# A change to a kernel

A Trainium2 kernel in Tile for eight cores. Each change is traced through the code before it is run; then its result is given, and at the end why.

## The inputs

From the reference program:

~~~python
kernel_name = 'mk_seq_postln_d2_jaxref_r8_9a316b'
~~~

The reference program's inputs, by name, type and shape, before any split over the cores:

~~~text
L0_attn_x: bfloat16 [16, 256, 128]
L0_attn_q_w: bfloat16 [16, 64, 128]
L0_attn_q_b: bfloat16 [16, 1, 64]
L0_attn_k_w: bfloat16 [16, 64, 128]
L0_attn_k_b: bfloat16 [16, 1, 64]
L0_attn_v_w: bfloat16 [16, 64, 128]
L0_attn_v_b: bfloat16 [16, 1, 64]
L0_attn_l_w: bfloat16 [128, 1024]
L0_attn_l_b: bfloat16 [1, 128]
L0_ffn_gate_w: bfloat16 [64, 128]
L0_ffn_gate_bias: bfloat16 [64]
L0_ffn_Wg: bfloat16 [64, 88, 128]
L0_ffn_Wu: bfloat16 [64, 88, 128]
L0_ffn_Wd: bfloat16 [64, 128, 88]
L0_ffn_Sg: bfloat16 [176, 128]
L0_ffn_Su: bfloat16 [176, 128]
L0_ffn_Sd: bfloat16 [128, 176]
L1_attn_wq: bfloat16 [128, 128]
L1_attn_bq: bfloat16 [128]
L1_attn_wk: bfloat16 [128, 128]
L1_attn_bk: bfloat16 [128]
L1_attn_wv: bfloat16 [128, 128]
L1_attn_bv: bfloat16 [128]
L1_attn_wo: bfloat16 [128, 128]
L1_attn_bo: bfloat16 [128]
L1_attn_rot_cos: bfloat16 [512, 4]
L1_attn_rot_sin: bfloat16 [512, 4]
L1_ffn_CB: bfloat16 [128, 128]
L1_ffn_SCB: bfloat16 [128]
L1_ffn_bias: bfloat16 [128]
~~~

## The kernel

This version passes the check below.

~~~python
import contextlib
import numpy as np
import ml_dtypes
import concourse.bass as bass
from concourse import mybir
BF = mybir.dt.bfloat16
F32 = mybir.dt.float32
AF = mybir.ActivationFunctionType
OP = mybir.AluOpType
AX = mybir.AxisListType
def input_shard_spec():
    return {"L0_attn_x": (("core_a", "core_b", "hbm"), None, None)}
def _consts():
    ident = np.eye(128, dtype=np.float32)
    sel = np.zeros((128, 4, 128), np.float32)
    for eg in range(4):
        for p in range(128):
            sel[eg * 16 + p // 8, eg, p] = 1.0
    p = np.arange(128)
    kmask = np.zeros((128, 64), np.float32)
    kmask[:] = (((p % 32) // 8)[:, None] == (np.arange(64) // 16)[None, :])
    vmask = np.zeros((128, 32), np.float32)
    vmask[:] = (((p % 64) // 16)[:, None] == (np.arange(32) // 8)[None, :])
    rep8 = (np.arange(128)[None, :] % 8 == p[:, None]).astype(np.float32)
    hsel = ((p % 32)[:, None] == ((p % 64) // 16)[None, :]).astype(np.float32)
    cen = np.eye(128, dtype=np.float32) - 1.0 / 128.0
    return np.concatenate([ident, sel.reshape(128, 512), kmask, vmask, rep8, cen, hsel], axis=1)
def kernel(tc, ins, outs):
    nc = tc.nc
    out = outs[0]
    PE, DVE, ACT, POOL, SP = nc.tensor, nc.vector, nc.scalar, nc.gpsimd, nc.sync
    cst_d = nc.inline_tensor(_consts().astype(ml_dtypes.bfloat16), name="cst_bf")
    id32_d = nc.inline_tensor(np.eye(128, dtype=np.float32), name="cst_id32")
    with (
        tc.sbuf_pool(name="w", bufs=1) as W,
        tc.sbuf_pool(name="work", bufs=2) as S,
        tc.psum_pool(name="ps", bufs=4) as PS,
        tc.psum_pool(name="pm", bufs=2) as PM,
        tc.psum_pool(name="pacc", bufs=2) as PA,
        contextlib.ExitStack() as stack,
        tc.manual_schedule(),
    ):
        def wt(shape, name, d=BF):
            return W.tile(shape, d, name=name)
        def mm(name="mm", d=F32):
            return PM.tile([128, 2048 // (4 if d == F32 else 2)], d, name=name, tag="mm")
        def sb(name="s"):
            return PS.tile([128, 512], F32, name=name, tag="s")
        x_d = ins["L0_attn_x"]
        xT = wt([128, 512], "xT")
        wkT = wt([128, 1024], "wkT")
        wqT = wt([128, 1024], "wqT")
        wvT = wt([128, 1024], "wvT")
        kb = wt([128, 8], "kb")
        vb = wt([128, 1024], "vb")
        cst = wt([128, 128 + 512 + 64 + 32 + 128 + 128 + 128], "cst")
        ident = cst[:, 0:128]
        sel = cst[:, 128:640].rearrange("p (g q) -> p g q", g=4)
        kmask = cst[:, 640:704]
        vmask = cst[:, 704:736]
        rep8 = cst[:, 736:864]
        cen = cst[:, 864:992]
        hsel = cst[:, 992:1120]
        id32 = wt([128, 128], "id32", F32)
        xtok = wt([128, 4, 128], "xtok")
        def hpd(k):
            return ins[k][:, :, :].rearrange("h p d -> (h p) d")
        def bload(eng, key, n, name, pool=None):
            t = (pool or wt)([128, n], name)
            eng.dma_start(out=t[:], in_=ins[key][:, :].flatten().partition_broadcast(128)
                          if len(ins[key].shape) == 2 else ins[key][:].partition_broadcast(128))
            return t
        wdn = [wt([128, 16, 88], f"wdn{g}") for g in range(4)]
        lwT = wt([128, 8, 128], "lwT")
        gwT = wt([128, 64], "gwT")
        sgT = wt([128, 176], "sgT")
        suT = wt([128, 176], "suT")
        wgT = [wt([128, 128, 11], f"wgT{g}") for g in range(4)]
        wuT = [wt([128, 128, 11], f"wuT{g}") for g in range(4)]
        sdn = wt([128, 176], "sdn")
        def load_wdn(g):
            SP.dma_start(out=wdn[g][:], in_=ins["L0_ffn_Wd"][g * 16:(g + 1) * 16].rearrange("e h i -> h e i"))
        idb = wt([128, 128], "idb")
        ACT.dma_start(
            out=xtok[:].rearrange("p (b i) d -> p b (i d)", b=2),
            in_=x_d[:, :, :].rearrange("b (p i) d -> p b (i d)", i=2))
        ACT.dma_start(out=idb[:], in_=cst_d[:, 0:128])
        POOL.dma_start(out=kb[:], in_=ins["L0_attn_k_b"][:, :, :].flatten().rearrange("(a q) -> q a", q=128))
        mhalf = wt([128, 2], "mhalf", F32)
        POOL.memset(mhalf[:], -0.5)
        SP.dma_start_transpose(wkT[:], hpd("L0_attn_k_w"))
        SP.dma_start_transpose(wqT[:], hpd("L0_attn_q_w"))
        SP.dma_start_transpose(wvT[:], hpd("L0_attn_v_w"))
        SP.dma_start(out=vb[:], in_=ins["L0_attn_v_b"][:, :, :].flatten().partition_broadcast(128))
        lb = bload(POOL, "L0_attn_l_b", 128, "lb")
        POOL.dma_start(out=id32[:], in_=id32_d[:, :])
        gb = bload(POOL, "L0_ffn_gate_bias", 64, "gb")
        SP.dma_start(out=cst[:], in_=cst_d[:, :])
        load_wdn(0)
        SP.dma_start_transpose(lwT[:], ins["L0_attn_l_w"][:, :])
        SP.dma_start_transpose(gwT[:], ins["L0_ffn_gate_w"][:, :])
        SP.dma_start_transpose(sgT[:], ins["L0_ffn_Sg"][:, :])
        SP.dma_start_transpose(suT[:], ins["L0_ffn_Su"][:, :])
        SP.dma_start(out=sdn[:], in_=ins["L0_ffn_Sd"][:, :])
        for g in range(4):
            SP.dma_start_transpose(wgT[g][:].rearrange("d p a -> d (p a)"),
                                   ins["L0_ffn_Wg"][g * 16:(g + 1) * 16].rearrange("e i d -> (e i) d"))
            SP.dma_start_transpose(wuT[g][:].rearrange("d p a -> d (p a)"),
                                   ins["L0_ffn_Wu"][g * 16:(g + 1) * 16].rearrange("e i d -> (e i) d"))
            if g < 3:
                load_wdn(g + 1)
        sq = {}
        for k in ("wk", "wq", "wv", "wo"):
            sq[k] = wt([128, 128], k + "T1")
            SP.dma_start_transpose(sq[k][:], ins["L1_attn_" + k][:, :])
        cbT0 = wt([128, 128], "cbT0")
        SP.dma_start_transpose(cbT0[:], ins["L1_ffn_CB"][:, :])
        for b in range(2):
            xp = mm("xp", BF)
            for i in range(2):
                PE.transpose(xp[:, i * 128:(i + 1) * 128], xtok[:, 2 * b + i, :], idb[:])
            DVE.tensor_copy(xT[:, b * 256:(b + 1) * 256].rearrange("d (p i) -> d i p", i=2),
                            xp[:, :256].rearrange("d (i p) -> d i p", i=2))
        gbh = wt([128, 64], "gbh", F32)
        POOL.tensor_scalar(gbh[:], gb[:], 0.5, None, op0=OP.add)
        xr = wt([128, 4, 128], "xr", F32)
        POOL.tensor_tensor(xr[:], xtok[:], lb[:].unsqueeze(1).to_broadcast([128, 4, 128]), op=OP.add)
        dmy = wt([128, 1], "dmy", F32)
        wdT = [wt([128, 11, 128], f"wdT{g}") for g in range(4)]
        sdT = wt([128, 2, 128], "sdT")
        def prep_wd(k):
            tp = mm("wdp", BF)
            if k == 6:
                for s in range(2):
                    PE.transpose(tp[:88, s * 128:(s + 1) * 128], sdn[:, s * 88:(s + 1) * 88], ident)
                DVE.tensor_copy(sdT[:88].rearrange("p s h -> p (s h)"), tp[:88, :256])
                return
            idx = list(range(k * 8, min(k * 8 + 8, 44)))
            for n, t in enumerate(idx):
                g, a = divmod(t, 11)
                PE.transpose(tp[:, n * 128:(n + 1) * 128],
                             wdn[g][:].rearrange("h e i -> h (e i)")[:, a:1408:11], ident)
            n0 = 0
            while n0 < len(idx):
                g, a = divmod(idx[n0], 11)
                n1 = n0
                while n1 < len(idx) and idx[n1] // 11 == g:
                    n1 += 1
                DVE.tensor_copy(wdT[g][:, a:a + n1 - n0, :],
                                tp[:, n0 * 128:n1 * 128].rearrange("p (a h) -> p a h", h=128))
                n0 = n1
        P1 = {}
        def load_l1():
            P1["bo"] = bload(SP, "L1_attn_bo", 128, "bo")
            P1["scb"] = bload(SP, "L1_ffn_SCB", 128, "scb")
            P1["fb"] = bload(SP, "L1_ffn_bias", 128, "fb")
            P1["bocol"] = wt([128, 1], "bocol")
            SP.dma_start(out=P1["bocol"][:], in_=ins["L1_attn_bo"][:].unsqueeze(1))
            P1["won"] = wt([128, 128], "won")
            SP.dma_start(out=P1["won"][:], in_=ins["L1_attn_wo"][:, :])
            bvr = P1["bvr"] = wt([128, 64], "bvr")
            r8 = P1["r8"] = wt([8, 34], "r8")
            SP.dma_start(out=r8[:, 0:16], in_=ins["L1_attn_bq"][:].rearrange("(c d) -> d c", d=8))
            SP.dma_start(out=r8[:, 16:32], in_=ins["L1_attn_bk"][:].rearrange("(c d) -> d c", d=8))
            for two in range(2):
                SP.dma_start(out=r8[two:8:2, 32:33], in_=ins["L1_attn_rot_cos"][256].unsqueeze(1))
                SP.dma_start(out=r8[two:8:2, 33:34], in_=ins["L1_attn_rot_sin"][256].unsqueeze(1))
            for half in range(2):
                SP.dma_start(
                    out=bvr[half * 64:(half + 1) * 64, :].rearrange("p (j d) -> p j d", d=8),
                    in_=ins["L1_attn_bv"][:].rearrange("(j c d) -> c j d", c=2, d=8)[half].partition_broadcast(64))
            csd = P1["csd"] = wt([128, 8], "csd")
            SP.dma_start(out=csd[:, 0:4], in_=ins["L1_attn_rot_cos"][256].partition_broadcast(128))
            SP.dma_start(out=csd[:, 4:8], in_=ins["L1_attn_rot_sin"][256].partition_broadcast(128))
        load_l1()
        wks = wt([128, 16, 4, 8], "wks")
        wqs = wt([128, 16, 4, 8], "wqs")
        MB = wt([128, 16, 64], "MB")
        cbT = wt([128, 128], "cbT")
        W2 = wt([128, 128], "W2")
        WO2 = wt([128, 128], "WO2")
        eps = wt([128, 1], "eps", F32)
        POOL.memset(eps[:], 1e-5)
        r8s = wt([128, 34], "r8s", F32)
        bqr = r8s[:, 0:16]
        def prep_l1():
            sq2 = wt([128, 8], "sq2", F32)
            csd = P1["csd"]
            POOL.tensor_tensor(sq2[:], csd[:], csd[:], op=OP.mult)
            c2 = wt([128, 4], "c2", F32)
            POOL.tensor_tensor(c2[:], sq2[:, 0:4], sq2[:, 4:8], op=OP.add)
            kscale = wt([128, 4], "kscale", F32)
            POOL.tensor_scalar(kscale[:], c2[:], float(1.0 / np.sqrt(8.0)), None, op0=OP.mult)
            wk_sc = wt([128, 128], "wk_sc")
            POOL.tensor_tensor(
                wk_sc[:].rearrange("m (c k two) -> m c k two", c=16, two=2),
                sq["wk"][:].rearrange("m (c k two) -> m c k two", c=16, two=2),
                kscale[:].unsqueeze(1).unsqueeze(3).to_broadcast([128, 16, 4, 2]), op=OP.mult)
            POOL.tensor_copy(wks[:], wk_sc[:].rearrange("m (c d) -> m c d", d=8).unsqueeze(2).to_broadcast([128, 16, 4, 8]))
            POOL.tensor_copy(wqs[:], sq["wq"][:].rearrange("m (c d) -> m c d", d=8).unsqueeze(2).to_broadcast([128, 16, 4, 8]))
            r8p = mm("r8p")
            PE.matmul(r8p[:, :34], rep8[:8], P1["r8"][:], start=True, stop=True)
            DVE.tensor_copy(r8s[:], r8p[:, :34])
            cq2 = wt([128, 2], "cq2", F32)
            POOL.tensor_tensor(cq2[:], r8s[:, 32:34], r8s[:, 32:34], op=OP.mult)
            krow = wt([128, 1], "krow", F32)
            POOL.tensor_tensor(krow[:], cq2[:, 0:1], cq2[:, 1:2], op=OP.add)
            bks = wt([128, 16], "bks", F32)
            POOL.tensor_scalar(bks[:], r8s[:, 16:32], krow[:], float(1.0 / np.sqrt(8.0)), op0=OP.mult, op1=OP.mult)
            POOL.tensor_tensor(MB[:], kmask.unsqueeze(1).to_broadcast([128, 16, 64]),
                               bks[:].unsqueeze(2).to_broadcast([128, 16, 64]), op=OP.mult)
            sc127 = wt([128, 128], "sc127", F32)
            POOL.tensor_scalar(sc127[:], P1["scb"][:], 1.0 / 127.0, None, op0=OP.mult)
            POOL.tensor_tensor(cbT[:], cbT0[:], sc127[:], op=OP.mult)
        def prep_w2():
            wp = mm("wp")
            PE.matmul(wp[:, :128], cen, cbT[:], start=True, stop=False)
            PE.matmul(wp[:, :128], cen, ident, start=False, stop=True)
            ACT.activation(W2[:], wp[:, :128], AF.Copy)
            wp2 = mm("wp2")
            PE.matmul(wp2[:, :128], P1["won"][:], W2[:], start=True, stop=True)
            ACT.activation(WO2[:], wp2[:, :128], AF.Copy)
        def layernorm(zp, res, y):
            z = S.tile([128, 2, 128], F32, name="z")
            DVE.tensor_tensor(z[:], zp, res, op=OP.add)
            st = S.tile([128, 2, 6], F32, name="st")
            mv = S.tile([128, 2, 2], F32, name="mv")
            for i in range(2):
                DVE.bn_stats(st[:, i, :], z[:, i, :])
            for i in range(2):
                DVE.bn_aggr(mv[:, i, :], st[:, i, :])
            ve = S.tile([128, 2], F32, name="ve")
            POOL.tensor_scalar(ve[:], mv[:, :, 1], 1e-5, None, op0=OP.add)
            rs = S.tile([128, 2], F32, name="rs")
            POOL.tensor_tensor(rs[:], ve[:], mhalf[:], op=OP.pow)
            for i in range(2):
                DVE.tensor_scalar(y[:, i, :], z[:, i, :], mv[:, i, 0:1], rs[:, i:i + 1],
                                  op0=OP.subtract, op1=OP.mult)
        every = wt([128, 2, 8, 256], "every")
        mine = wt([128, 2, 256], "mine")
        ccs = []
        col = contextlib.ExitStack()
        def enter_collective():
            ccs.append(col.enter_context(
                tc.collective(replica_groups=[list(range(8))], shared_outs=[every[:]], sems=2)))
        DEN_LO, DEN_HI = 1.0e-15, 1.0e25
        N_OK = 128 * 576
        ok = wt([128, 576], "ok")
        den0s = wt([128, 64], "den0s", F32)
        ones = wt([128, 1], "ones")
        POOL.memset(ones[:], 1.0)
        total = wt([1, 1], "total", F32)
        total_i = wt([1, 1], "total_i", mybir.dt.int32)
        def in_range(eng, flag, v, lo, hi):
            n = flag.shape[1]
            le = S.tile([128, n], BF, name=f"le{n}")
            eng.tensor_scalar(le[:], v, hi, None, op0=OP.is_le)
            if eng is DVE:
                DVE.scalar_tensor_tensor(flag, v, lo, le[:], op0=OP.is_ge, op1=OP.mult)
            else:
                ge = S.tile([128, n], BF, name=f"ge{n}")
                eng.tensor_scalar(ge[:], v, lo, None, op0=OP.is_ge)
                eng.tensor_tensor(flag, ge[:], le[:], op=OP.mult)
        def count_ok():
            cp = mm("count")
            PE.matmul(cp[:1, 0:256], ones[:], ok[:, 64:320], start=True, stop=False)
            PE.matmul(cp[:1, 0:256], ones[:], ok[:, 320:576], start=False, stop=False)
            PE.matmul(cp[:1, 0:64], ones[:], ok[:, 0:64], start=False, stop=True)
            junk = S.tile([1, 256], F32, name="junk")
            ACT.activation(junk[:], cp[:1, 0:256], AF.Copy, accum_out=total[:])
            POOL.tensor_copy(total_i[:], total[:])
        def forward(safe):
            def prep(f, *a):
                if not safe:
                    f(*a)
            l0 = contextlib.ExitStack()
            W0 = l0.enter_context(tc.sbuf_pool(name="l0", bufs=1))
            def w0(shape, name, d=BF):
                return W0.tile(shape, d, name=name)
            NEG, POS = -1.0e30, 1.0e30
            gsx = wt([128, 4, 12], "gsx", F32)
            POOL.memset(gsx[:], NEG)
            V = w0([128, 4, 1024], "V")
            qT = w0([128, 8, 512], "qT")
            kT = w0([128, 8, 512], "kT")
            den0 = wt([128, 2, 8, 2, 2], "den0", F32)
            rden0 = wt([128, 2, 8, 2, 2], "rden0", F32)
            ctxT = w0([128, 8, 512], "ctxT")
            x1 = wt([128, 4, 128], "x1", F32)
            x1T = wt([128, 512], "x1T")
            x1Tl = wt([128, 512], "x1Tl")
            def proj_qk(hp):
                kp = mm()
                PE.matmul(kp[:], wkT[:, hp * 128:(hp + 1) * 128], xT[:], start=True, stop=True)
                DVE.tensor_scalar(kT[:, hp, :], kp[:], kb[:, hp:hp + 1], None, op0=OP.add)
                qp = mm()
                PE.matmul(qp[:], wqT[:, hp * 128:(hp + 1) * 128], xT[:], start=True, stop=True)
                if hp < 2 or hp % 2:
                    ACT.activation(qT[:, hp, :], qp[:], AF.Copy)
                else:
                    DVE.tensor_copy(qT[:, hp, :], qp[:])
            def proj_v(tt, half):
                vp = mm()
                PE.matmul(vp[:], xT[:, tt * 128:(tt + 1) * 128], wvT[:, half * 512:(half + 1) * 512], start=True, stop=True)
                DVE.tensor_tensor(V[:, tt, half * 512:(half + 1) * 512], vp[:], vb[:, half * 512:(half + 1) * 512], op=OP.add)
            def scores(b, hp):
                E = W0.tile([128, 2, 2, 256], BF, name="E", bufs=6)
                sps = [sb("s0"), sb("s1")]
                for kt in range(2):
                    for hl in range(2):
                        r = slice(hl * 64, hl * 64 + 64)
                        c0 = b * 256 + kt * 128
                        PE.matmul(sps[hl][:, kt * 256:(kt + 1) * 256], kT[r, hp, c0:c0 + 128],
                                  qT[r, hp, b * 256:(b + 1) * 256], start=True, stop=True)
                if safe:
                    mx = W0.tile([128, 2, 2], F32, name="mx", bufs=2)
                    nmx = W0.tile([128, 2, 2], F32, name="nmx", bufs=2)
                    for hl in range(2):
                        DVE.tensor_reduce(mx[:, hl], sps[hl][:].rearrange("p (k q) -> p k q", k=2), axis=AX.X, op=OP.max)
                    DVE.tensor_scalar(nmx[:], mx[:], -0.125, None, op0=OP.mult)
                for hl in range(2):
                    for kt in range(2):
                        ACT.activation(E[:, hl, kt, :], sps[hl][:, kt * 256:(kt + 1) * 256], AF.Exp,
                                       bias=nmx[:, hl, kt:kt + 1] if safe else 0.0,
                                       scale=0.125, accum_out=den0[:, b, hp, kt, hl:hl + 1])
                return E
            cps = {}
            def scale_v(b, hp):
                DVE.reciprocal(rden0[:, b, hp], den0[:, b, hp])
                vs = W0.tile([128, 2, 2, 64], BF, name="vs", bufs=5)
                POOL.tensor_tensor(
                    vs[:], V[:, 2 * b:2 * b + 2, hp * 128:(hp + 1) * 128].rearrange("p k (h e) -> p k h e", h=2),
                    rden0[:, b, hp].unsqueeze(3).to_broadcast([128, 2, 2, 64]), op=OP.mult)
                return vs
            def ctx(b, hp, E, vs):
                if hp % 2 == 0:
                    cps[b] = PA.tile([128, 512], F32, name="cp", tag="acc")
                cp = cps[b]
                for kt in range(2):
                    for hl in range(2):
                        PE.matmul(cp[hl * 64:hl * 64 + 64, (hp % 2) * 256:(hp % 2) * 256 + 256], vs[:, kt, hl, :],
                                  E[:, hl, kt, :], start=(kt == 0), stop=(kt == 1))
                if hp % 2 == 1:
                    DVE.tensor_copy(ctxT[:, hp - 1:hp + 1, b * 256:(b + 1) * 256],
                                    cp[:].rearrange("p (h q) -> p h q", h=2))
            def oproj(b):
                yp = mm("yp")
                for i in range(2):
                    for hp in range(8):
                        PE.matmul(yp[:, i * 128:(i + 1) * 128], ctxT[:, hp, b * 256 + i:(b + 1) * 256:2], lwT[:, hp, :],
                                  start=(hp == 0), stop=(hp == 7))
                layernorm(yp[:, :256].rearrange("p (i d) -> p i d", i=2), xr[:, 2 * b:2 * b + 2, :], x1[:, 2 * b:2 * b + 2, :])
            def x1_t(b):
                tp = mm("tp")
                for i in range(2):
                    PE.transpose(tp[:, i * 128:(i + 1) * 128], x1[:, 2 * b + i, :], id32[:])
                cs = slice(b * 256, (b + 1) * 256)
                ACT.activation(x1T[:, cs], tp[:, :256], AF.Copy)
                DVE.tensor_tensor(x1Tl[:, cs], tp[:, :256], x1T[:, cs], op=OP.subtract)
            def half_tile(n, b):
                R, wg, wu, _ = weights(n)
                gu = sb("gu")
                cs = slice(b * 256, (b + 1) * 256)
                PE.matmul(gu[:R, 0:256], wg, x1T[:, cs], start=True, stop=True)
                PE.matmul(gu[:R, 256:512], wu, x1T[:, cs], start=True, stop=True)
                if b == 0:
                    live[n] = (S.tile([128, 512], BF, name="A0", bufs=HALF), S.tile([128, 512], BF, name="U0", bufs=HALF))
                A, U = live[n]
                ACT.activation(A[:R, cs], gu[:R, 0:256], AF.Silu)
                ACT.activation(U[:R, cs], gu[:R, 256:512], AF.Copy)
            tiles = [("s", s) for s in range(2)] + [(g, a) for g in range(4) for a in range(11)]
            NT, EARLY, HALF = len(tiles), 14, 8
            live = {}
            def weights(n):
                g, a = tiles[n]
                if g == "s":
                    return 88, sgT[:, a * 88:(a + 1) * 88], suT[:, a * 88:(a + 1) * 88], sdT[:88, a, :]
                return 128, wgT[g][:, :, a], wuT[g][:, :, a], wdT[g][:, a, :]
            steps = [(b, hp) for b in range(2) for hp in range(8)]
            extra = {0: [lambda: proj_v(0, 0), lambda: proj_v(1, 0)],
                     2: [lambda: proj_v(0, 1)], 3: [lambda: proj_v(1, 1)],
                     5: [lambda: proj_v(2, 0)], 6: [lambda: proj_v(3, 0)], 7: [lambda: prep(prep_wd, 0)],
                     8: [lambda: proj_v(2, 1), lambda: proj_v(3, 1)], 9: [lambda: prep(prep_wd, 1)], 10: [lambda: prep(prep_wd, 2)],
                     11: [lambda: prep(prep_wd, 3), lambda: prep(prep_wd, 6)],
                     12: [lambda: oproj(0)], 13: [lambda: prep(prep_wd, 4)], 14: [lambda: x1_t(0), lambda: prep(prep_wd, 5)]}
            pend, pend2 = [], []
            proj_qk(0)
            for n, (b, hp) in enumerate(steps):
                pend.append((b, hp, scores(b, hp)))
                if n == 0:
                    proj_qk(1)
                if b == 0 and hp + 2 < 8:
                    proj_qk(hp + 2)
                if len(pend) > 1:
                    pb, ph, E = pend.pop(0)
                    pend2.append((pb, ph, E, scale_v(pb, ph)))
                for f in extra.get(n, []):
                    f()
                if len(pend2) > 2:
                    ctx(*pend2.pop(0))
            pb, ph, E = pend.pop(0)
            pend2.append((pb, ph, E, scale_v(pb, ph)))
            half_tile(0, 0)
            half_tile(1, 0)
            ctx(*pend2.pop(0))
            half_tile(2, 0)
            ctx(*pend2.pop(0))
            half_tile(3, 0)
            ctx(*pend2.pop(0))
            half_tile(4, 0)
            oproj(1)
            for n in range(5, HALF):
                half_tile(n, 0)
            x1_t(1)
            prep(prep_l1)
            DVE.tensor_copy(den0s[:], den0[:].rearrange("p b h k l -> p (b h k l)"))
            lg = mm("lg")
            for tt in range(4):
                cs = slice(tt * 128, (tt + 1) * 128)
                PE.matmul(lg[:, tt * 64:(tt + 1) * 64], x1T[:, cs], gwT[:], start=True, stop=False)
                PE.matmul(lg[:, tt * 64:(tt + 1) * 64], x1Tl[:, cs], gwT[:], start=False, stop=True)
            th = wt([128, 256], "th", F32)
            ACT.activation(th[:], lg[:, :256], AF.Tanh, scale=0.5)
            sc = wt([128, 4, 64], "sc", F32)
            scc = wt([128, 4, 64], "scc", F32)
            DVE.scalar_tensor_tensor(scc[:], th[:].rearrange("p (a e) -> p a e", a=4), 0.5,
                                     gbh[:].unsqueeze(1).to_broadcast([128, 4, 64]), op0=OP.mult, op1=OP.add)
            DVE.tensor_scalar(sc[:].rearrange("p a e -> p (a e)"), th[:], 0.5, 0.5, op0=OP.mult, op1=OP.add)
            g3 = scc[:].rearrange("p a (g e) -> p (a g) e", e=8)
            hi = wt([128, 32, 4], "hi", F32)
            lo = wt([128, 32, 4], "lo", F32)
            DVE.tensor_tensor(hi[:], g3[:, :, 0:4], g3[:, :, 4:8], op=OP.max)
            DVE.tensor_tensor(lo[:], g3[:, :, 0:4], g3[:, :, 4:8], op=OP.min)
            for n in (2, 1):
                nh = wt([128, 32, n], f"hi{n}", F32)
                nl = wt([128, 32, n], f"lo{n}", F32)
                na = wt([128, 32, n], f"la{n}", F32)
                DVE.tensor_tensor(na[:], hi[:, :, 0:n], hi[:, :, n:2 * n], op=OP.min)
                DVE.tensor_tensor(nl[:], lo[:, :, 0:n], lo[:, :, n:2 * n], op=OP.max)
                DVE.tensor_tensor(nl[:], nl[:], na[:], op=OP.max)
                DVE.tensor_tensor(nh[:], hi[:, :, 0:n], hi[:, :, n:2 * n], op=OP.max)
                hi, lo = nh, nl
            DVE.tensor_tensor(gsx[:, :, 0:8], hi[:].rearrange("p (a g) o -> p a (g o)", a=4),
                              lo[:].rearrange("p (a g) o -> p a (g o)", a=4), op=OP.add)
            g8 = wt([128, 4, 8], "g8", F32)
            grep = wt([128, 4, 12], "grep", F32)
            for tt in range(4):
                DVE.max(g8[:, tt, :], gsx[:, tt, 0:8])
            DVE.memset(g8[:, :, 4:8], NEG)
            for tt in range(4):
                DVE.match_replace(grep[:, tt, :], g8[:, tt, :], gsx[:, tt, :], POS)
            gm = wt([128, 4, 8], "gm", F32)
            DVE.tensor_scalar(gm[:], grep[:, :, 0:8], 1.0e29, None, op0=OP.is_ge)
            msk = wt([128, 4, 64], "msk", F32)
            DVE.tensor_tensor(msk[:].rearrange("p a (g e) -> p (a g) e", e=8), g3,
                              gm[:].rearrange("p a g -> p (a g)").unsqueeze(2).to_broadcast([128, 32, 8]), op=OP.mult)
            e8 = wt([128, 4, 8], "e8", F32)
            rep = wt([128, 4, 64], "rep", F32)
            sw = wt([128, 4, 64], "sw", F32)
            swn = wt([128, 4], "swn", F32)
            for tt in range(4):
                DVE.max(e8[:, tt, :], msk[:, tt, :])
            for tt in range(4):
                DVE.match_replace(rep[:, tt, :], e8[:, tt, :], msk[:, tt, :], POS)
            for tt in range(4):
                DVE.scalar_tensor_tensor(sw[:, tt, :], rep[:, tt, :], 1.0e29, sc[:, tt, :], op0=OP.is_ge, op1=OP.mult,
                                         accum_out=swn[:, tt:tt + 1])
            swe = wt([128, 4], "swe", F32)
            DVE.tensor_scalar(swe[:], swn[:], 1e-20, None, op0=OP.add)
            swr = wt([128, 4], "swr", F32)
            DVE.reciprocal(swr[:], swe[:])
            rw = wt([128, 4, 64], "rw")
            for tt in range(4):
                DVE.tensor_scalar(rw[:, tt, :], sw[:, tt, :], swr[:, tt:tt + 1], 2.5, op0=OP.mult, op1=OP.mult)
            def rw_t():
                rwp = mm("rwp", BF)
                for tt in range(4):
                    PE.transpose(rwp[:64, tt * 128:(tt + 1) * 128], rw[:, tt, :], ident)
                DVE.tensor_copy(rwT[:], rwp[:64, :512])
            def rw_bcast(g):
                bp = mm("bp")
                PE.matmul(bp[:], sel[:64, g, :], rwT[:], start=True, stop=True)
                if g:
                    ACT.activation(rwb[g][:], bp[:], AF.Copy)
                else:
                    DVE.tensor_copy(rwb[g][:], bp[:])
            rwT = wt([64, 512], "rwT")
            rwb = [wt([128, 512], f"rwb{g}") for g in range(4)]
            l0.close()
            moe = contextlib.ExitStack()
            M = moe.enter_context(tc.sbuf_pool(name="moe", bufs=1))
            acc = PA.tile([128, 512], F32, name="acc", tag="acc")
            def up_gate(n, by_act):
                R, wg, wu, _ = weights(n)
                pool = mm if n % 3 == 2 and n >= EARLY else sb
                gp, up = pool("gp"), pool("up")
                PE.matmul(gp[:R], wg, x1T[:], start=True, stop=True)
                PE.matmul(up[:R], wu, x1T[:], start=True, stop=True)
                A = M.tile([128, 512], BF, name="A", bufs=EARLY - HALF + 7)
                ACT.activation(A[:R], gp[:R], AF.Silu)
                if by_act:
                    U = M.tile([128, 512], BF, name="U", bufs=EARLY - HALF + 6)
                    ACT.activation(U[:R], up[:R], AF.Copy)
                    up = U
                live[n] = (A, up)
            def gate1(n, eng):
                R = weights(n)[0]
                A, U = live[n]
                g = tiles[n][0]
                if g == "s":
                    H = M.tile([128, 512], BF, name="H", bufs=10)
                    DVE.tensor_tensor(H[:R], U[:R], A[:R], op=OP.mult)
                    live[n] = (H, None)
                    return
                B = M.tile([128, 512], BF, name="B", bufs=8)
                if eng is POOL:
                    POOL.tensor_tensor(B[:], U[:], rwb[g][:], op=OP.mult)
                    live[n] = (B, A[:])
                else:
                    DVE.tensor_tensor(B[:], U[:], A[:], op=OP.mult)
                    live[n] = (B, rwb[g][:])
            def gate2(n):
                B, other = live[n]
                if other is not None:
                    H = M.tile([128, 512], BF, name="H", bufs=10)
                    DVE.tensor_tensor(H[:], B[:], other, op=OP.mult)
                    live[n] = (H, None)
                ready.append(n)
            order, ready = [], []
            def down(n):
                R, _, _, wd = weights(n)
                H, _ = live.pop(n)
                for tt in range(4):
                    PE.matmul(acc[:, tt * 128:(tt + 1) * 128], H[:R, tt * 128:(tt + 1) * 128], wd,
                              start=(len(order) == 0 and tt == 0), stop=(len(order) == NT - 1 and tt == 3))
                order.append(n)
            for n in range(HALF):
                half_tile(n, 1)
            for n in range(HALF, EARLY - 1):
                up_gate(n, True)
            gate1(0, DVE)
            rw_t()
            gate1(1, DVE)
            rw_bcast(0)
            up_gate(EARLY - 1, True)
            ready += [0, 1]
            gate1(2, POOL)
            for m in (3, 4):
                gate1(m, DVE)
            for m in (3, 4):
                gate2(m)
            rw_bcast(1)
            back = list(range(5, EARLY))
            fast, slow, prev = [], [(EARLY + 1, 2)], None
            for n in range(EARLY, NT + 1):
                if n < NT:
                    up_gate(n, n % 2 == 0)
                    if n % 2 == 0:
                        gate1(n, POOL)
                while len(ready) > 2:
                    down(ready.pop(0))
                if prev is not None and prev % 2:
                    gate1(prev, DVE)
                if back and n % 5 in (0, 2):
                    m = back.pop(0)
                    if n % 5:
                        gate1(m, DVE)
                        fast.append(m)
                    else:
                        gate1(m, POOL)
                        slow.append((n + 2, m))
                if fast:
                    gate2(fast.pop(0))
                if prev is not None:
                    if prev % 2:
                        fast.append(prev)
                    else:
                        slow.append((n + 1, prev))
                while slow and slow[0][0] <= n:
                    gate2(slow.pop(0)[1])
                prev = n
                if n in (EARLY + 2, EARLY + 8):
                    rw_bcast(2 if n == EARLY + 2 else 3)
                if n == EARLY + 10:
                    prep(prep_w2)
                if n == EARLY + 14 and not safe:
                    in_range(POOL, ok[:, 0:64], den0s[:], DEN_LO, DEN_HI)
            rest = fast + [m for _, m in slow]
            for m in back:
                gate1(m, DVE)
                if rest:
                    gate2(rest.pop(0))
                rest.append(m)
                while len(ready) > 2:
                    down(ready.pop(0))
            for m in rest:
                gate2(m)
            for m in ready:
                down(m)
            ACT.preload_act_table_set("natural_log_exp_and_others")
            moe.close()
            l1 = contextlib.ExitStack()
            W1 = l1.enter_context(tc.sbuf_pool(name="l1", bufs=1))
            def w1(shape, name, d=BF):
                return W1.tile(shape, d, name=name)
            if not safe:
                enter_collective()
            x2 = w1([128, 4, 128], "x2")
            x2r = w1([128, 4, 128], "x2r", F32)
            x2T = w1([128, 2, 256], "x2T")
            Kb = w1([128, 2, 16, 64], "Kb")
            Qm = w1([128, 2, 16, 4, 16], "Qm")
            Qa = w1([128, 2, 16, 2, 16], "Qa")
            Qs = w1([128, 2, 16, 16], "Qs")
            Qf = w1([128, 2, 2, 16, 8], "Qf")
            Vn = w1([128, 8, 64], "Vn")
            Vb = w1([128, 8, 8, 32], "Vb")
            x2bT = w1([128, 2, 256], "x2bT")
            Qr = w1([128, 2, 8, 64], "Qr")
            wv_e = sq["wv"][:].rearrange("m (j c d) -> m c j d", c=2, d=8)
            kmb = kmask.unsqueeze(1).to_broadcast([128, 8, 64])
            bo, fb, bvr = P1["bo"], P1["fb"], P1["bvr"]
            def stats(z, on_act=True):
                st = S.tile([128, 2, 6], F32, name="st")
                mv = S.tile([128, 2, 2], F32, name="mv")
                for i in range(2):
                    DVE.bn_stats(st[:, i, :], z[:, i, :])
                for i in range(2):
                    DVE.bn_aggr(mv[:, i, :], st[:, i, :])
                lv = S.tile([128, 2], F32, name="lv")
                rs = S.tile([128, 2], F32, name="rs")
                if on_act:
                    ACT.activation(lv[:], mv[:, :, 1], AF.Ln, bias=eps[:])
                    ACT.activation(rs[:], lv[:], AF.Exp, scale=-0.5)
                else:
                    POOL.tensor_scalar(lv[:], mv[:, :, 1], 1e-5, None, op0=OP.add)
                    POOL.tensor_tensor(rs[:], lv[:], mhalf[:], op=OP.pow)
                return mv, rs
            def normed(y, z, mv, rs):
                for i in range(2):
                    DVE.tensor_scalar(y[:, i, :], z[:, i, :], mv[:, i, 0:1], rs[:, i:i + 1],
                                      op0=OP.subtract, op1=OP.mult)
            def ln2_z(b):
                z = S.tile([128, 2, 128], F32, name="z")
                DVE.tensor_tensor(z[:], acc[:, b * 256:(b + 1) * 256].rearrange("p (i d) -> p i d", i=2),
                                  x1[:, 2 * b:2 * b + 2, :], op=OP.add)
                return z
            def x2_transpose(b):
                tp = mm("tp2", BF)
                for i in range(2):
                    PE.transpose(tp[:, i * 128:(i + 1) * 128], x2[:, 2 * b + i, :], ident)
                src = tp[:, :256].rearrange("d (i p) -> d i p", i=2)
                dst = x2T[:, b, :].rearrange("d (p i) -> d i p", i=2)
                DVE.tensor_copy(dst, src)
            def l1_res(b):
                bs = slice(2 * b, 2 * b + 2)
                POOL.tensor_tensor(x2bT[:, b], x2T[:, b], P1["bocol"][:].to_broadcast([128, 256]), op=OP.add)
                POOL.tensor_tensor(x2r[:, bs, :], x2[:, bs, :], bo[:].unsqueeze(1).to_broadcast([128, 2, 128]), op=OP.add)
            def l1_proj(b, wsrc, half, pool):
                kp = pool("kp")
                for c8 in range(8):
                    c = half * 8 + c8
                    for g in range(4):
                        PE.matmul(kp[g * 32:(g + 1) * 32, c8 * 64:(c8 + 1) * 64],
                                  wsrc[:, c].rearrange("m h d -> m (h d)"),
                                  x2T[:, b, g * 64:(g + 1) * 64], start=True, stop=True)
                return kp[:].rearrange("r (c t) -> r c t", c=8)
            def l1_k(b, half):
                cs = slice(half * 8, half * 8 + 8)
                DVE.tensor_tensor(Kb[:, b, cs], l1_proj(b, wks, half, mm), kmb, op=OP.mult)
                DVE.tensor_tensor(Kb[:, b, cs], Kb[:, b, cs], MB[:, cs], op=OP.add)
            def l1_q(b, half, pool=None):
                kp = l1_proj(b, wqs, half, pool or mm)
                if b == 0:
                    ACT.activation(Qr[:, half], kp, AF.Copy)
                    kp = Qr[:, half]
                return lambda: DVE.tensor_tensor(
                    Qm[:, b, half * 8:half * 8 + 8].rearrange("r c h t -> r c (h t)"), kp, kmb, op=OP.mult)
            def l1_qfin(b):
                DVE.tensor_tensor(Qa[:, b].rearrange("r c h t -> r c (h t)"),
                                  Qm[:, b, :, 0:2].rearrange("r c h t -> r c (h t)"),
                                  Qm[:, b, :, 2:4].rearrange("r c h t -> r c (h t)"), op=OP.add)
                DVE.tensor_tensor(Qs[:, b], Qa[:, b, :, 0], Qa[:, b, :, 1], op=OP.add)
                DVE.tensor_tensor(Qf[:, b].rearrange("r i t c -> r c i t"),
                                  Qs[:, b].rearrange("r (c i) t -> r c i t", i=2),
                                  bqr.rearrange("r (c i) -> r c i", i=2).unsqueeze(3).to_broadcast([128, 8, 2, 16]),
                                  op=OP.add)
            def l1_v(b):
                vp = mm("vp1")
                for g in range(4):
                    for c2i in range(2):
                        PE.matmul(vp[c2i * 64:(c2i + 1) * 64, g * 64:(g + 1) * 64],
                                  x2T[:, b, g * 64:(g + 1) * 64], wv_e[:, c2i], start=True, stop=True)
                DVE.tensor_tensor(Vn[:, b * 4:b * 4 + 4], vp[:, :256].rearrange("p (a f) -> p a f", a=4),
                                  bvr[:].unsqueeze(1).to_broadcast([128, 4, 64]), op=OP.add)
                for a in range(b * 4, b * 4 + 4):
                    POOL.tensor_tensor(Vb[:, a].rearrange("p j (h d) -> p j h d", d=8),
                                       Vn[:, a].rearrange("p (j d) -> p j d", d=8).unsqueeze(2).to_broadcast([128, 8, 4, 8]),
                                       vmask.rearrange("p (h d) -> p h d", d=8).unsqueeze(1).to_broadcast([128, 8, 4, 8]),
                                       op=OP.mult)
            nmT = w1([128, 2, 256], "nmT")
            def l1_max(b):
                mh = S.tile([128, 2, 2, 4, 4], F32, name="mh")
                for g in range(4):
                    r = slice(g * 32, (g + 1) * 32)
                    for i in range(2):
                        for half in range(2):
                            sp = sb("smax")
                            PE.matmul(sp[:], Qf[r, b, i].rearrange("r t c -> r (t c)"),
                                      Kb[r, b, half * 8:half * 8 + 8].rearrange("r c t -> r (c t)"),
                                      start=True, stop=True, tile_position=(g * 32, 0))
                            DVE.tensor_reduce(mh[:, half, i, g], sp[:].rearrange("q (c h t) -> q h c t", c=8, h=4),
                                              axis=AX.XY, op=OP.max)
                nm = S.tile([128, 2, 4, 32], BF, name="nm")
                POOL.memset(nm[:], 0.0)
                for i in range(2):
                    top = S.tile([128, 4, 4], F32, name="top")
                    DVE.tensor_tensor(top[:], mh[:, 0, i], mh[:, 1, i], op=OP.max)
                    DVE.tensor_scalar(nm[:, i, :, 0:4], top[:], -1.0, None, op0=OP.mult)
                tp = mm("tpm", BF)
                for i in range(2):
                    PE.transpose(tp[:, i * 128:(i + 1) * 128], nm[:, i].rearrange("q g h -> q (g h)"), ident)
                DVE.tensor_copy(nmT[:, b], tp[:, :256])
            def l1_scores(b, jp):
                if safe and jp == 0:
                    l1_k(b, 1)
                    l1_max(b)
                E1 = W1.tile([128, 4, 512], BF, name="E1", bufs=3)
                sps = [sb(f"l1s{g}") for g in range(4)]
                for g in range(4):
                    for j2 in range(2):
                        j = jp * 2 + j2
                        r = slice(g * 32, (g + 1) * 32)
                        PE.matmul(sps[g][:, j2 * 256:(j2 + 1) * 256],
                                  Kb[r, b, 2 * j:2 * j + 2, :].rearrange("r c t -> r (c t)"),
                                  Qf[r, b].rearrange("r i t c -> r (i t c)"), start=True, stop=not safe,
                                  tile_position=(g * 32, 0))
                        if safe:
                            PE.matmul(sps[g][:, j2 * 256:(j2 + 1) * 256], hsel[r, :], nmT[r, b], start=False, stop=True,
                                      tile_position=(g * 32, 0))
                for g in range(4):
                    ACT.activation(E1[:, g, :], sps[g][:], AF.Exp)
                return E1
            nds = {}
            def l1_pv(b, jp, E1):
                if jp == 0:
                    nds[b] = PA.tile([128, 512], F32, name="nd", tag="acc")
                nd = nds[b]
                for j2 in range(2):
                    j = jp * 2 + j2
                    for wi in range(2):
                        for g in range(4):
                            r = slice(g * 32, (g + 1) * 32)
                            PE.matmul(nd[r, wi * 256:(wi + 1) * 256],
                                      Vb[:, b * 4 + g, j, :] if wi == 0 else vmask,
                                      E1[:, g, j2 * 256:(j2 + 1) * 256],
                                      start=(j == 0 and wi == 0), stop=(j == 7 and wi == 1),
                                      tile_position=(0, g * 32))
            def l1_o(b):
                nd = nds[b]
                rd = S.tile([128, 256], F32, name="rd")
                if b == 0:
                    DVE.reciprocal(rd[:], nd[:, 256:512])
                    if not safe:
                        in_range(DVE, ok[:, 64:320], nd[:, 256:512], DEN_LO, DEN_HI)
                else:
                    ld = S.tile([128, 256], F32, name="ld")
                    ACT.activation(ld[:], nd[:, 256:512], AF.Ln)
                    ACT.activation(rd[:], ld[:], AF.Exp, scale=-1.0)
                    if not safe:
                        in_range(POOL, ok[:, 320:576], ld[:], float(np.log(DEN_LO)), float(np.log(DEN_HI)))
                oT = S.tile([128, 256], BF, name="oT")
                DVE.tensor_tensor(oT[:], nd[:, 0:256], rd[:], op=OP.mult)
                return oT
            def l1_out(b, oT):
                bs = slice(2 * b, 2 * b + 2)
                yp = mm("yp1")
                fp = mm("fp")
                for i in range(2):
                    PE.matmul(yp[:, i * 128:(i + 1) * 128], oT[:, i * 128:(i + 1) * 128], sq["wo"][:], start=True, stop=True)
                for i in range(2):
                    PE.matmul(fp[:, i * 128:(i + 1) * 128], x2bT[:, b, i:256:2], W2[:], start=(i == 0), stop=False)
                for i in range(2):
                    PE.matmul(fp[:, i * 128:(i + 1) * 128], oT[:, i * 128:(i + 1) * 128], WO2[:], start=False, stop=(i == 1))
                z = S.tile([128, 2, 128], F32, name="z")
                DVE.tensor_tensor(z[:], yp[:, :256].rearrange("p (i d) -> p i d", i=2), x2r[:, bs, :], op=OP.add)
                _, rs = stats(z, b == 1)
                if b == 1 and not safe:
                    count_ok()
                z4 = S.tile([128, 2, 128], F32, name="z4")
                for i in range(2):
                    DVE.scalar_tensor_tensor(z4[:, i, :], fp[:, i * 128:(i + 1) * 128], rs[:, i:i + 1], fb[:],
                                             op0=OP.mult, op1=OP.add)
                mv, rs = stats(z4, b == 1)
                normed(mine[:, b].rearrange("p (i d) -> p i d", i=2), z4, mv, rs)
            z0 = ln2_z(0)
            s0 = stats(z0)
            z1 = ln2_z(1)
            normed(x2[:, 0:2, :], z0, *s0)
            x2_transpose(0)
            s1 = stats(z1)
            l1_k(0, 0)
            q0 = l1_q(0, 0, sb)
            q1 = l1_q(0, 1, sb)
            q0()
            q1()
            l1_qfin(0)
            l1_v(0)
            E = {(0, 0): l1_scores(0, 0)}
            normed(x2[:, 2:4, :], z1, *s1)
            x2_transpose(1)
            if not safe:
                l1_k(0, 1)
            l1_res(0)
            def piece1():
                l1_v(1)
                l1_k(1, 0)
            def piece3():
                l1_q(1, 1)()
                l1_qfin(1)
            def piece4():
                if not safe:
                    l1_k(1, 1)
                l1_res(1)
            def piece6():
                l1_out(0, oTs.pop(0))
            pieces = {0: piece1, 1: lambda: l1_q(1, 0)(), 2: piece3, 3: piece4, 5: piece6}
            oTs = []
            seq = [(b, jp) for b in range(2) for jp in range(4)]
            for n, s_ in enumerate(seq):
                if n < 7:
                    E[seq[n + 1]] = l1_scores(*seq[n + 1])
                if n in pieces:
                    pieces[n]()
                l1_pv(*s_, E.pop(s_))
                if n == 3:
                    oTs.append(l1_o(0))
            l1_out(1, l1_o(1))
            l1.close()
        forward(False)
        n_ok = nc.values_load(total_i[0:1, 0:1], min_val=0, max_val=N_OK)
        with tc.If(n_ok < N_OK, preferred_fallthrough_block=False):
            forward(True)
        cc = ccs[0]
        for b in range(2):
            cc.remote_dma_broadcast_einops(every[:, b], mine[:, b], remote_sem=cc.sems[b], repeat="R p f -> S p R f")
        for b in range(2):
            cc.wait_inc(cc.sems[b], 16, acquire=[every[:, b]])
        col.close()
        for b in range(2):
            SP.dma_start(
                out=out[:, :, :].rearrange("(r b) (p i) d -> b p r (i d)", b=2, i=2)[b], in_=every[:, b])
~~~

## The check

Each version is built for the chip and then run in the instruction-level simulator with its race detector on. The run must end, and the outputs must be finite and agree with the reference within bounds. A version can fail by a data race, a semaphore race, a deadlock, NaN or inf, wrong values, a read of memory that it has not written, or a refusal by the build. The simulator fills memory that was never written with NaN and refuses most reads of bytes that still belong to an earlier tile. Tile gives a tile its slot at its first write; tiles of one tag take their slots in the order in which the code first writes them, while other ready work may be reordered; a deadlock over slots is found when the kernel is built.

## Change 1, to the kernel above

~~~diff
--- before.py
+++ after.py
@@ -220,7 +220,7 @@
             wp2 = mm("wp2")
             PE.matmul(wp2[:, :128], P1["won"][:], W2[:], start=True, stop=True)
             ACT.activation(WO2[:], wp2[:, :128], AF.Copy)
-        def layernorm(zp, res, y):
+        def layernorm(zp, res, y, fill):
             z = S.tile([128, 2, 128], F32, name="z")
             DVE.tensor_tensor(z[:], zp, res, op=OP.add)
             st = S.tile([128, 2, 6], F32, name="st")
@@ -233,6 +233,7 @@
             POOL.tensor_scalar(ve[:], mv[:, :, 1], 1e-5, None, op0=OP.add)
             rs = S.tile([128, 2], F32, name="rs")
             POOL.tensor_tensor(rs[:], ve[:], mhalf[:], op=OP.pow)
+            fill()
             for i in range(2):
                 DVE.tensor_scalar(y[:, i, :], z[:, i, :], mv[:, i, 0:1], rs[:, i:i + 1],
                                   op0=OP.subtract, op1=OP.mult)
@@ -295,7 +296,7 @@
                 DVE.tensor_scalar(kT[:, hp, :], kp[:], kb[:, hp:hp + 1], None, op0=OP.add)
                 qp = mm()
                 PE.matmul(qp[:], wqT[:, hp * 128:(hp + 1) * 128], xT[:], start=True, stop=True)
-                if hp < 2 or hp % 2:
+                if hp % 2 == 0 or hp == 1:
                     ACT.activation(qT[:, hp, :], qp[:], AF.Copy)
                 else:
                     DVE.tensor_copy(qT[:, hp, :], qp[:])
@@ -343,13 +344,13 @@
                 if hp % 2 == 1:
                     DVE.tensor_copy(ctxT[:, hp - 1:hp + 1, b * 256:(b + 1) * 256],
                                     cp[:].rearrange("p (h q) -> p h q", h=2))
-            def oproj(b):
+            def oproj(b, fill):
                 yp = mm("yp")
                 for i in range(2):
                     for hp in range(8):
                         PE.matmul(yp[:, i * 128:(i + 1) * 128], ctxT[:, hp, b * 256 + i:(b + 1) * 256:2], lwT[:, hp, :],
                                   start=(hp == 0), stop=(hp == 7))
-                layernorm(yp[:, :256].rearrange("p (i d) -> p i d", i=2), xr[:, 2 * b:2 * b + 2, :], x1[:, 2 * b:2 * b + 2, :])
+                layernorm(yp[:, :256].rearrange("p (i d) -> p i d", i=2), xr[:, 2 * b:2 * b + 2, :], x1[:, 2 * b:2 * b + 2, :], fill)
             def x1_t(b):
                 tp = mm("tp")
                 for i in range(2):
@@ -377,12 +378,12 @@
                     return 88, sgT[:, a * 88:(a + 1) * 88], suT[:, a * 88:(a + 1) * 88], sdT[:88, a, :]
                 return 128, wgT[g][:, :, a], wuT[g][:, :, a], wdT[g][:, a, :]
             steps = [(b, hp) for b in range(2) for hp in range(8)]
-            extra = {0: [lambda: proj_v(0, 0), lambda: proj_v(1, 0)],
-                     2: [lambda: proj_v(0, 1)], 3: [lambda: proj_v(1, 1)],
-                     5: [lambda: proj_v(2, 0)], 6: [lambda: proj_v(3, 0)], 7: [lambda: prep(prep_wd, 0)],
-                     8: [lambda: proj_v(2, 1), lambda: proj_v(3, 1)], 9: [lambda: prep(prep_wd, 1)], 10: [lambda: prep(prep_wd, 2)],
-                     11: [lambda: prep(prep_wd, 3), lambda: prep(prep_wd, 6)],
-                     12: [lambda: oproj(0)], 13: [lambda: prep(prep_wd, 4)], 14: [lambda: x1_t(0), lambda: prep(prep_wd, 5)]}
+            extra = {1: [lambda: proj_v(0, 0), lambda: proj_v(1, 0)],
+                     3: [lambda: proj_v(0, 1)], 4: [lambda: proj_v(1, 1)], 6: [lambda: prep(prep_wd, 0)],
+                     7: [lambda: proj_v(2, 0), lambda: proj_v(3, 0)], 8: [lambda: prep(prep_wd, 1)],
+                     9: [lambda: proj_v(2, 1)], 10: [lambda: proj_v(3, 1)], 11: [lambda: prep(prep_wd, 2)],
+                     12: [lambda: oproj(0, lambda: prep(prep_wd, 6))], 13: [lambda: prep(prep_wd, 3)],
+                     14: [lambda: x1_t(0)], 15: [lambda: prep(prep_wd, 4)]}
             pend, pend2 = [], []
             proj_qk(0)
             for n, (b, hp) in enumerate(steps):
@@ -408,7 +409,7 @@
             half_tile(3, 0)
             ctx(*pend2.pop(0))
             half_tile(4, 0)
-            oproj(1)
+            oproj(1, lambda: prep(prep_wd, 5))
             for n in range(5, HALF):
                 half_tile(n, 0)
             x1_t(1)
@@ -557,7 +558,7 @@
                     up_gate(n, n % 2 == 0)
                     if n % 2 == 0:
                         gate1(n, POOL)
-                while len(ready) > 2:
+                while len(ready) > (2 if n < NT - 5 else 2 + n - (NT - 5)):
                     down(ready.pop(0))
                 if prev is not None and prev % 2:
                     gate1(prev, DVE)
~~~

### Trace

1. The hunks, in order.
- `layernorm` gains a `fill` argument and calls `fill()` between the POOL `pow` and the two DVE `tensor_scalar` writes of `y`.
- `proj_qk`: the evacuation of `qp` moves between ACT and DVE; it touches `qT[:, hp, :]` and tag "mm".
- `oproj(b, fill)` passes `fill` on.
- `extra`: the trips of `proj_v` and `prep_wd` change; touched are `V`, `wdT`, `sdT` and tag "mm" (bufs=2).
- `oproj(1, lambda: prep(prep_wd, 5))` takes the last transposes.
- The down loop's threshold becomes `2 if n < NT - 5 else 2 + n - (NT - 5)`; it touches `ready` and tag "H" (bufs=10).

2. `fill` in `layernorm`. Before the call, `z`, `st`, `mv`, `ve` and `rs` are written; `yp` is consumed by `DVE.tensor_tensor(z[:], zp, res, op=OP.add)`. Does `fill` take a slot still needed? `prep_wd` allocates one "mm" tile, `wdp`, and does not use tag "z" or "rs". With two "mm" slots, `yp` holds one and has had its last reader already, so `wdp` gets a slot either way. In the safe pass `prep` does nothing, since it tests `if not safe`. Every call of `layernorm` is in `oproj`, and both calls of `oproj` supply two arguments. The signatures agree.

3. `proj_qk`. For hp = 0, 1, 2, 4, 6 the copy is on ACT; for 3, 5, 7 on DVE. Each hp still writes `qT[:, hp, :]` exactly once. ACT and DVE may both read fp32 from PSUM and write bf16 to SBUF. `scores(0, hp)` at trip hp follows `proj_qk(hp)`: 0 before the loop, 1 in trip 0 after `scores(0, 0)`, and hp+2 in trip hp. So heads 2 to 7 are written two trips ahead. Nothing is read early here.

4. `prep_wd` coverage. The new places are k=0 at trip 6, 1 at 8, 2 at 11, 6 inside `oproj(0, ...)` at 12, 3 at 13, 4 at 15, and 5 inside `oproj(1, ...)`. All of 0 to 6 occur once. k=5 covers t = 40 to 43, which is g=3, a=7 to 10. The first reader of `wdT`/`sdT` is `down`, which comes after routing, later than `oproj(1)`. Every part of the down weights has a writer ahead of its reader.

5. `proj_v` against its reader. The writer is `DVE.tensor_tensor(V[:, tt, half * 512:(half + 1) * 512], ...)`. The reader is in `scale_v`: `V[:, 2 * b:2 * b + 2, hp * 128:(hp + 1) * 128]`. The loop, which no hunk alters, runs in this order: `pend.append((b, hp, scores(b, hp)))`, `proj_qk`, then `if len(pend) > 1:` with `pend2.append((pb, ph, E, scale_v(pb, ph)))`, and only then `for f in extra.get(n, []): f()`. Does every `proj_v` still come before the `scale_v` that needs it?

6. Trip 0: `pend` has length 1, so there is no `scale_v`. `extra.get(0, [])` is now empty; formerly both `proj_v(0, 0)` and `proj_v(1, 0)` ran here. Trip 1: `pend` has length 2, and (0, 0) is popped. `scale_v(0, 0)` issues the POOL multiply that reads `V[:, 0:2, 0:128]`. After that, `extra[1]` calls `proj_v(0, 0)` and `proj_v(1, 0)`, the first writes to `V` anywhere in this pass. The read thus stands before the write in the program by one block.

7. Can anything else have written those bytes? `V = w0([128, 4, 1024], "V")` is a fresh tile of pool "l0", made in `forward`; no memset and no DMA names it. Can dependency tracking turn the order around? Tile takes dependencies from the order in which accesses are traced: a read followed by a write makes a write-after-read edge, so `proj_v` would wait for the read, not supply it. The pass is also under `tc.manual_schedule()`. The read therefore finds no written data; `V` has not even had the first write that gives a tile its slot. What it would see is NaN fill or bytes that the tile does not own, which the check names as a failed read.

8. The other trips of `V`.
- Trip 5 runs `scale_v(0, 4)`, needing columns 512 to 639 of tt 0 and 1; `proj_v(0, 1)` at 3 and `proj_v(1, 1)` at 4 precede it.
- Trip 9 runs `scale_v(1, 0)`, with `proj_v(2, 0)` and `proj_v(3, 0)` at 7.
- Trip 13 runs `scale_v(1, 4)`, with the writers at 9 and 10.

Only head (0, 0) is out of order; head (0, 1) at trip 2 reads after `extra[1]`.

9. The down loop. NT = 2 + 44 = 46, so the threshold is 2 up to n = 41, then 3, 4, 5, 6, 7 at n = 42 to 46. Can ten "H" slots run out? `back` has nine members, popped at n = 15, 17, 20, 22, 25, 27, 30, 32, 35, so it is empty well before 41. From trip 41 on each trip adds one ready tile, number n-2, through `fast` or `slow`. After trip 41 `ready` holds 3; after 42, 4; after 43, 5; after 44, 6; after 45, 7; after 46, 8. `rest` then holds tile 45, and its H is the ninth. Nine fit in ten. `order` still reaches 46 entries, so `start` falls on the first and `stop` on the last matmul into `acc`.

10. Weighing. The hunks on `layernorm`, `qT`, `prep_wd` and the down threshold close. The move of `proj_v(0, 0)` and `proj_v(1, 0)` from trip 0 to trip 1 does not: `scale_v(0, 0)` reads `V` before any write, on every schedule, because program order itself has the read first. It is met early in the first pass, ahead of any wrong number at the output. The NaN that would follow, or a refusal at build time of a tile read with no slot, is the less likely label. The forecast is a failure by a read of unwritten memory.

Verdict before the run: it reads memory that it has not written, or goes out of bounds (chance of passing: 3 in 100).

### Result

The version read memory that it had not written, or went out of bounds.

~~~text
concourse.bass_interp.WorkerFailure: Worker process crashed during simulation: 1 (exit code 1), 2 (exit code 1), 3 (exit code 1), 4 (exit code 1), 5 (exit code 1), 6 (exit code 1), 7 (exit code 1), 8 (exit code 1)
Worker 1 raised RuntimeError: Attempt to read data for sbuf tensor V_243 (id: 72) accessed memory that's uninitialized
(The other workers' errors are in this exception's `raised`, and on stderr.)
~~~

## Trying a fix

Steps 5 to 7 of the trace found this fault: the message's `V_243` is the tile `V`, read uninitialized by `scale_v(0, 0)` in trip 1 before `extra[1]` writes it. Only key 1 is at fault; key 0 supplies both projections one trip earlier.

~~~diff
--- before.py
+++ after.py
@@ -379,5 +379,5 @@
                 return 128, wgT[g][:, :, a], wuT[g][:, :, a], wdT[g][:, a, :]
             steps = [(b, hp) for b in range(2) for hp in range(8)]
-            extra = {1: [lambda: proj_v(0, 0), lambda: proj_v(1, 0)],
+            extra = {0: [lambda: proj_v(0, 0), lambda: proj_v(1, 0)],
                      3: [lambda: proj_v(0, 1)], 4: [lambda: proj_v(1, 1)], 6: [lambda: prep(prep_wd, 0)],
                      7: [lambda: proj_v(2, 0), lambda: proj_v(3, 0)], 8: [lambda: prep(prep_wd, 1)],
~~~

Trip 0 now writes columns 0 to 511 of token tiles 0 and 1, before `scale_v(0, 0)` in trip 1. Later readers, in trips 5, 9 and 13, already follow their writers. No slot or byte is added, and every "mm" wait still points to earlier code. The late downs need nine of ten "H" slots. A second fault hidden behind the early crash is the small remaining risk. Chance of passing: 95 in 100.

The patched version passed the check.

The pass confirms that the two projections have to be traced ahead of `scale_v(0, 0)`; the patched version was not run on a chip. The patch cures the fault and adds no wait beyond the one that the read needs. It gives up one part of the change, the move of these two calls to trip 1. Calling them in trip 1 just before `if len(pend) > 1:` would have kept that. The other hunks passed together, and no run tested one alone.

## Why change 1 failed

The rule comes from the code and the check: for most reads, this multiply's among them, the bytes of a tile that an instruction reads must be written by an instruction that stands earlier in program order. Before the change, both projections ran in trip 0, where `pend` holds one entry and no `scale_v` is called, so the order of the two blocks inside a trip did not matter to them.

A chip would be harmed too (not run): the multiply would scale whatever bytes lay in SBUF, and the context of step (0, 0), a pair of heads, would be wrong.

The trace in hindsight. The forecast was right, by the right cause. Steps 5 to 7 decided it, and they hold. The recount of step 9 holds as well: the threshold is 2 at n = 41, then 3 to 7, `ready` is 8 after trip 46, and the ninth H is within ten. The result settles the doubt in step 10 between a build refusal, NaN and an uninitialized read: the build went through and the simulator stopped at the read. The patched version passed with the remaining hunks kept, so the closings of steps 2, 3, 4, 8 and 9 fit it.

To carry over. When producer calls move to another trip of a software-pipelined loop, check within that trip whether the consumer is issued before or after the producer's call, starting with the first trip in which the consumer runs.
